# Mamba state-space layer and an attention layer with conditioning on batch groups

A Trainium2 kernel in raw Bass, and a series of changes to it. Each change is traced through the code, then its result is given.

The state-space part walks over groups of two batch rows, and each group has 64 units: four channel blocks of sixteen states. The Scalar engine writes decays into the four-slot PSUM ring `dA`, GpSimd writes inputs into the four-slot ring `dbu`, and the Vector engine scans each unit, in place for a "D" pair of states or into `hS` for a "G" pair. The Vector engine multiplies D pairs by C into `hC`, GpSimd multiplies G pairs in `hS` in place, and the Tensor engine accumulates both into `Y`, which `gate_y`, `turn_y` and `take_y` then move on to `yzF`. The list `SIDE` places the projections and the convolution at slots of the 64-slot body, in three PSUM banks used in turn. Every engine has its own instruction stream, and counted semaphores such as `scan_done`, `hcD_done`, `yP_done` and `zs_done` order accesses between streams.

## The inputs

The reference program's inputs, by name, type and shape:

~~~text
x: float32 [64, 128, 512]
cond_2048: float32 [64, 1024]
mask_BxS_ik0: int32 [64, 128]
L0_cond_ln_g: float32 [512]
L0_cond_ln_b: float32 [512]
L0_cond_ada_w: float32 [1536, 1024]
L0_cond_ada_b: float32 [1536]
L0_cond_in_proj_w: float32 [2048, 512]
L0_cond_conv_w: float32 [1024, 4]
L0_cond_conv_b: float32 [1024]
L0_cond_x_proj_w: float32 [96, 1024]
L0_cond_dt_proj_w: float32 [1024, 64]
L0_cond_dt_proj_b: float32 [1024]
L0_cond_A_log: float32 [1024, 16]
L0_cond_D_param: float32 [1024]
L0_cond_out_proj_w: float32 [512, 1024]
L1_cond_norm_scale: float32 [512]
L1_cond_norm_bias: float32 [512]
L1_cond_Wq: float32 [512, 512]
L1_cond_bq: float32 [512]
L1_cond_Wk: float32 [512, 512]
L1_cond_bk: float32 [512]
L1_cond_Wv: float32 [512, 512]
L1_cond_bv: float32 [512]
L1_cond_film_emb_W: float32 [1024, 1024]
L1_cond_film_emb_b: float32 [1024]
L1_cond_film_norm_scale: float32 [512]
L1_cond_film_norm_bias: float32 [512]
L1_cond_film_out_W: float32 [512, 512]
L1_cond_film_out_b: float32 [512]
~~~

## The kernel

This version passes the check below. Parts that the changes do not touch are left out, as marked.

~~~python
from contextlib import ExitStack
import concourse.bass as bass
from concourse import mybir
F32 = mybir.dt.float32
I32 = mybir.dt.int32
ALU = mybir.AluOpType
ACT = mybir.ActivationFunctionType
AX = mybir.AxisListType
P = 128
D = 512
DI = 1024
NST = 16
RANK = 64
TAPS = 4
COND = 1024
HD = 32
EPS = 1e-5
KD = D // P
KI = DI // P
GB = 2
GT = GB * P
UNITS = NST * 4
XD = RANK + 2 * NST
def wait(eng, sem, value):
    if isinstance(value, int) and value <= 0:
        return
    eng.wait_ge(sem, value)
def sp_wait(sp, sem, value):
    wait(sp, sem, value)
    sp.nop(nofuse=True)
KINDS = "GDGDDGDD"
D_PAIRS = [p for p, kind in enumerate(KINDS) if kind == "D"]
G_PAIRS = [p for p, kind in enumerate(KINDS) if kind == "G"]
ND, NGP = len(D_PAIRS), len(G_PAIRS)
D_ACC = [6, 10, 11, 15, 17]
G_ACC = [7, 12, 17]
G_LAG = 3
SIDE = [
    ("Z", 0, 0, [0, 0, 2, 2]),
    ("DT", 1, 0, [2]),
    ("Z", 1, 0, [3, 4, 5, 5]),
    ("XI", 2, 1, [7, 8, 8, 9]),
    ("O", 0, -1, [9, 10, 12, 13, 13, 14, 14, 15]),
    ("CV", 1, 1, [16, 16, 18, 18]),
    ("DT", 2, 0, [18]),
    ("XI", 3, 1, [19, 20, 20, 21]),
    ("O", 1, -1, [24, 24, 25, 25, 26, 27, 28, 29]),
    ("CV", 2, 1, [29, 30, 30, 32]),
    ("DT", 3, 0, [33]),
    ("CV", 3, 1, [33, 34, 34, 35]),
    ("Z", 2, 0, [37, 37, 39, 40]),
    ("Z", 3, 0, [40, 41, 41, 42]),
    ("XP", 0, 1, [44, 45, 45, 46]),
    ("XN", 0, 2, [48]),
    ("XN", 1, 2, [48]),
    ("DT", 0, 1, [50]),
    ("XI", 0, 2, [51, 52, 52, 53]),
    ("XI", 1, 2, [55, 56, 56, 57]),
    ("CV", 0, 2, [57, 58, 59, 60]),
]
BANKS = 3
SIGS = ("Z", "CV", "DT")
PARTS = {"Z": 4, "O": 8, "XI": 4, "CV": 4, "XP": 4, "DT": 1, "XN": 1}
Z_BLOCK = [(0, 0), (1, 0), (0, 1), (1, 1)]
A_AFTER = {"Z": 2, "CV": 2, "DT": 2, "XN": 2, "XI": 2, "XP": 2}
DT_COPY = 6
D_AFTER = {"Z": 4, "CV": 4, "DT": 4, "O": 2}
G_AFTER = {"O": 4}
YZ_AT = [18, 34, 50, 66]
YT_AT = [20, 36, 52, 68]
YF_AT = [22, 38, 54, 70]
DMM_AT = [6, 22, 38, 54]
Q_STATS, Q_AGGR, Q_RSTD, Q_NMR, Q_XHAT = 34, 35, 38, 40, 42
B_RING = 4
A_RING = 4
C_RING = 4
PAIRS = UNITS // 2
FAR = 1e30
def mamba(nc, ctx, NG, W, C, io):
    def sb(name, shape, dt=F32):
        return ctx.enter_context(nc.sbuf_tensor(name, shape, dt))
    def sem(name):
        return ctx.enter_context(nc.semaphore(name))
    x_in = sb("x_in", [P, GB, D])
    stats = sb("stats", [P, GB, 6])
    mv = sb("mv", [P, GB, 2])
    lnv = sb("lnv", [P, GB])
    rstd = sb("rstd", [P, GB])
    nmr = sb("nmr", [P, GB])
    xnF = [sb(f"xnF{i}", [P, KD, GT]) for i in range(2)]
    xin = [sb(f"xin{i}", [P, 2, GB, TAPS - 1 + P]) for i in range(2)]
    u = [sb(f"u{i}", [P, KI, GT]) for i in range(2)]
    tmp = [sb(f"tmp{i}", [P, D]) for i in range(2)]
    xd = sb("xd", [XD + 1, GT])
    dt = [sb(f"dt{i}", [P, 2, GT]) for i in range(2)]
    du = [sb(f"du{i}", [P, 2, GT]) for i in range(2)]
    bc = sb("bc", [P, 2, NST, GT])
    dbu = [sb(f"dbu{i}", [P, 2, 2, GT]) for i in range(B_RING)]
    hS = [sb(f"hS{i}", [P, 2, 2, GT]) for i in range(2)]
    hC = [sb(f"hC{i}", [P, 2, 2, GT]) for i in range(C_RING)]
    zs = sb("zs", [P, GB, D])
    yz = sb("yz", [P, GB, 2 * P])
    yzF = [[sb(f"yzF{j}{i}", [P, 2, GB, P]) for i in range(2 if j < 2 else 1)] for j in range(4)]
    gb = sb("gb", [P, D])
    xres = sb("xres", [P, D])
    bank = [ctx.enter_context(nc.psum_tensor(f"side{i}", [P, 512], F32)) for i in range(BANKS)]
    dA = ctx.enter_context(nc.psum_tensor("dA", [P, A_RING, 2, GT], F32))
    Y = ctx.enter_context(nc.psum_tensor("Y", [P, GB, 2 * P], F32))
    x_loaded, xres_loaded, gate_loaded, x1_stored, b_stored = (
        sem(n) for n in ("x_loaded", "xres_loaded", "gate_loaded", "x1_stored", "b_stored"))
    b_loaded = [sem(f"b_loaded{k}") for k in range(4)]
    c_loaded = [sem(f"c_loaded{k}") for k in range(4)]
    init_done, dA_ready, dbu_ready, scan_done, hcD_done, hcP_done, yD_done, yP_done = (
        sem(n) for n in ("init_done", "dA_ready", "dbu_ready", "scan_done", "hcD_done", "hcP_done", "yD_done", "yP_done"))
    bn_done, stats_done, lnv_done, rstd_done, neg_done, nmr_done, xhat_done = (
        sem(n) for n in ("bn_done", "stats_done", "lnv_done", "rstd_done", "neg_done", "nmr_done", "xhat_done"))
    filled = {k: sem("filled_" + k) for k in PARTS}
    xn_done, xin_done, u_done, xd_done, dt_done, zs_done, og_done = (
        sem(n) for n in ("xn_done", "xin_done", "u_done", "xd_done", "dt_done", "zs_done", "og_done"))
    step0, step1, sig_done = ({k: sem(f"{s}_{k}") for k in SIGS} for s in ("step0", "step1", "sig"))
    du_done, dtc_done, dmm_done, yz_done, yt_done, yzf_done, x1_done = (
        sem(n) for n in ("du_done", "dtc_done", "dmm_done", "yz_done", "yt_done", "yzf_done", "x1_done"))
    PER_GROUP = {"Z": 4, "XN": 2, "XI": 4, "CV": 4, "XP": 1, "DT": 4, "O": 2}
    EMPTIED = {"Z": zs_done, "XN": xn_done, "XI": xin_done, "CV": u_done, "XP": xd_done, "DT": dtc_done, "O": og_done}
    def nth(kind, j, g):
        return g * PER_GROUP[kind] + (j + 1)
    def inside(at, d):
        return 0 <= at + d < NG
    def side_at(at):
        return [(kind, j, d, slots) for kind, j, d, slots in SIDE if inside(at, d)]
    def sigs_at(at):
        return [(kind, j, d) for kind, j, d, _ in side_at(at) if kind in SIGS]
    FIRST = -2
    side_base = {at: sum(len(side_at(i)) for i in range(FIRST, at)) for at in range(FIRST, NG + 1)}
    sig_base = {at: sum(len(sigs_at(i)) for i in range(FIRST, at)) for at in range(FIRST, NG + 1)}
    def earlier(back, c, at, g, listed):
        own = listed(at)
        i, a = c - back, at
        while i < 0:
            a -= 1
            if a < FIRST:
                return None
            i += len(listed(a))
        kind, j, d = listed(a)[i][:3]
        return kind, j, g + (d + a - at)
    def bank_freed(eng, g, q):
        old, go = (q - A_RING, g) if q >= A_RING else (q - A_RING + UNITS, g - 1)
        j, p = old // NST, old % NST // 2
        if KINDS[p] == "D":
            wait(eng, hcD_done, go * 4 * ND + (j * ND + D_PAIRS.index(p) + 1))
        else:
            wait(eng, scan_done, go * UNITS + (old + 1))
# ... lines 153 to 162 left out
    def _(sp):
        def load_b(sp, g, k):
            sp_wait(sp, dbu_ready, g * PAIRS - 8 + 2 * (k + 1))
            sp.dma_start(bc[:, 0, 4 * k:4 * k + 4, :], io["b"][4 * k:4 * k + 4, :].partition_broadcast(P)).then_inc(b_loaded[k], 16)
        def load_c(sp, g, k):
            sp_wait(sp, hcD_done, g * 4 * ND - ND + sum(i <= 2 * k + 1 for i in D_PAIRS))
            sp_wait(sp, hcP_done, g * 4 * NGP - NGP + sum(i <= 2 * k + 1 for i in G_PAIRS))
            sp.dma_start(bc[:, 1, 4 * k:4 * k + 4, :],
                         io["b"][NST + 4 * k:NST + 4 * k + 4, :].partition_broadcast(P)).then_inc(c_loaded[k], 16)
        def residual(sp, gq, b):
            n = gq * GB + b
            sp_wait(sp, x1_done, n)
            sp.dma_start(gb[:, :], io["gate"][bass.ds(n, 1), :].rearrange("b d -> (b d)").partition_broadcast(P)).then_inc(gate_loaded, 16)
            sp_wait(sp, x1_stored, n * 16)
            sp.dma_start(xres[:, :], io["x"][bass.ds(n, 1), :, :].rearrange("b t d -> (b t) d")).then_inc(xres_loaded, 16)
        def keep(sp, gq, b):
            n = gq * GB + b
            sp_wait(sp, x1_done, n + 1)
            sp.dma_start(io["x1"][bass.ds(n, 1), :, :].rearrange("b t d -> (b t) d"), xres[:, :]).then_inc(x1_stored, 16)
        def body(g, at):
            ge, gp, gq = g + 2, g + 1, g - 1
            if inside(at, 2):
                sp_wait(sp, filled["XN"], ge * 2)
                sp.dma_start(x_in[:, :, :], io["x"][bass.ds(ge * GB, GB), :, :].rearrange("b t d -> t b d")).then_inc(x_loaded, 16)
            if inside(at, 0):
                load_c(sp, g, 3)
            if inside(at, -1):
                for b in range(GB):
                    residual(sp, gq, b)
                    keep(sp, gq, b)
            if inside(at, 1):
                sp_wait(sp, xd_done, gp + 1)
                for k in range(4):
                    sp_wait(sp, b_loaded[k], 16 * gp)
                    sp_wait(sp, c_loaded[k], 16 * gp)
                sp.dma_start(io["b"], xd[RANK:XD, :]).then_inc(b_stored, 16)
                sp_wait(sp, b_stored, 16 * gp + 16)
                load_b(sp, gp, 0)
                load_b(sp, gp, 1)
                load_c(sp, gp, 0)
                load_b(sp, gp, 2)
                load_c(sp, gp, 1)
                load_b(sp, gp, 3)
                load_c(sp, gp, 2)
        over_groups(sp, body)
        sp.wait_ge(x1_stored, 16 * NG * GB)
    @block.tensor
    def _(pe):
        def accumulate(src):
            for n in range(2):
                for k in range(2):
                    for b in range(GB):
                        last = pe.matmul(Y[:, b, k * P:(k + 1) * P], src[:, n, k, b * P:(b + 1) * P], C["ident"][:, :],
                                         start=False, stop=False, is_transpose=True, skip_group_check=True)
            return last
        def vector_pair(g, j, m):
            i = j * ND + m
            wait(pe, hcD_done, g * 4 * ND + (i + 1))
            accumulate(hC[i % C_RING]).then_inc(yD_done, 1)
        def gpsimd_pair(g, j, m):
            i = j * NGP + m
            wait(pe, hcP_done, g * 4 * NGP + (i + 1))
            accumulate(hS[i % 2]).then_inc(yP_done, 1)
        def skip_term(g, j, par):
            wait(pe, yzf_done, g * 4 + j)
            wait(pe, u_done, g * 4 + (j + 1))
            for b in range(GB):
                for k in range(2):
                    last = pe.matmul(Y[:, b, k * P:(k + 1) * P], u[par][:, 2 * j + k, b * P:(b + 1) * P],
                                     W["skip"][:, 2 * j + k, :], start=(b == 0 and k == 0), stop=False, skip_group_check=True)
            last.then_inc(dmm_done, 1)
        def turn_y(g, j):
            wait(pe, yz_done, g * 4 + (j + 1))
            out = Y[:, :, :].rearrange("p b c -> p (b c)")
            for k in range(2):
                for b in range(GB):
                    s = (k * GB + b) * P
                    last = pe.transpose(out[:, s:s + P], yz[:, b, k * P:(k + 1) * P], C["ident"][:, :])
            last.then_inc(yt_done, 1)
        def piece(kind, j, out, part, own, par):
            half, two = part // 2, (2 * (part % 2), 2 * (part % 2) + 1)
            if kind == "Z":
                b, hf = Z_BLOCK[j]
                last = pe.matmul(out[:, :], xnF[par][:, part, b * P:(b + 1) * P],
                                 W["in"][:, part, DI + hf * D:DI + (hf + 1) * D], start=(part == 0), stop=(part == KD - 1))
            elif kind == "O":
                if part == 0:
                    wait(pe, yzf_done, own * 4 + 4)
                last = pe.matmul(out[:, :], yzF[part // 2][par if part < 4 else 0][:, part % 2, j, :], W["out"][:, part, :], start=(part == 0), stop=(part == KI - 1))
            elif kind == "XN":
                wait(pe, xhat_done, own * GB + GB)
                for e in range(2):
                    for b in range(GB):
                        s, k = (e * GB + b) * P, 2 * j + e
                        last = pe.transpose(out[:, s:s + P], x_in[:, b, k * P:(k + 1) * P], C["ident"][:, :])
            elif kind == "XI":
                if part == 0:
                    wait(pe, xn_done, own * 2 + 2)
                e = 2 * j + half
                for k in two:
                    last = pe.matmul(out[:, half * GT:(half + 1) * GT], W["in"][:, k, e * P:(e + 1) * P],
                                     xnF[par][:, k, :], start=(k == 0), stop=(k == KD - 1))
            elif kind == "CV":
                if part == 0:
                    wait(pe, xin_done, own * 4 + (j + 1))
                e = 2 * j + half
                for t in two:
                    last = pe.matmul(out[:, half * GT:(half + 1) * GT].rearrange("p (b t) -> p b t", b=GB),
                                     W["conv"][:, e, t, :], xin[j % 2][:, half, :, t:t + P], start=(t == 0), stop=(t == TAPS - 1))
            elif kind == "XP":
                if part == 0:
                    wait(pe, u_done, own * 4 + 4)
                for k in (2 * part, 2 * part + 1):
                    last = pe.matmul(out[0:XD, 0:GT], W["x"][:, k, 0:XD], u[par][:, k, :], start=(k == 0), stop=(k == KI - 1))
            elif kind == "DT":
                wait(pe, xd_done, own + 1)
                for i in range(2):
                    e = 2 * j + i
                    last = pe.matmul(out[:, i * GT:(i + 1) * GT], W["dt"][:, e * P:(e + 1) * P], xd[:, :], start=True, stop=True)
            if part == PARTS[kind] - 1:
                last.then_inc(filled[kind], 1)
        def body(g, at):
            side = side_at(at)
            for q in range(UNITS):
                for j in range(4):
                    t = YT_AT[j]
                    if q == t % UNITS and inside(at, -(t // UNITS)):
                        turn_y(g - t // UNITS, j)
                for j in range(4):
                    if q == DMM_AT[j] and inside(at, 0):
                        skip_term(g, j, at % 2)
                for j in range(4):
                    for m in range(ND):
                        t = 16 * j + D_ACC[m]
                        if q == t % UNITS and inside(at, -(t // UNITS)):
                            vector_pair(g - t // UNITS, j, m)
                    for m in range(NGP):
                        t = 16 * j + G_ACC[m]
                        if q == t % UNITS and inside(at, -(t // UNITS)):
                            gpsimd_pair(g - t // UNITS, j, m)
                for c, (kind, j, d, slots) in enumerate(side):
                    for part in range(PARTS[kind]):
                        if q == slots[part]:
                            if part == 0:
                                old = earlier(BANKS, c, at, g, side_at)
                                if old:
                                    wait(pe, EMPTIED[old[0]], nth(*old))
                            piece(kind, j, bank[(side_base[at] + c) % BANKS], part, g + d, (at + d) % 2)
        pe.wait_ge(init_done, 6)
        over_groups(pe, body)
    @block.scalar
    def _(act):
        act.preload_act_table_set("natural_log_exp_and_others")
        act.wait_ge(init_done, 6)
        def decay(g, q, e):
            j, n = q // NST, q % NST
            last = act.activation(dA[:, q % A_RING, e, :], dt[j % 2][:, e, :], ACT.Exp, scale=C["A"][:, 2 * j + e, n:n + 1])
            if e == 1:
                last.then_inc(dA_ready, 1)
        def simple(kind, j, src, own, par):
            wait(act, filled[kind], nth(kind, j, own))
            if kind == "XN":
                wait(act, filled["Z"], own * 4 - 4)
                for part in range(2):
                    for b in range(GB):
                        k, s = 2 * j + part, (part * GB + b) * P
                        last = act.activation(xnF[par][:, k, b * P:(b + 1) * P], src[:, s:s + P], ACT.Identity,
                                              scale=C["gm0"][:, bass.ds(own * GB + b, 1), k], bias=C["bm0"][:, bass.ds(own * GB + b, 1), k])
                last.then_inc(xn_done, 1)
            elif kind == "XI":
                wait(act, filled["CV"], own * 4 + (j - 1))
                act.activation(xin[j % 2][:, :, :, TAPS - 1:].rearrange("p e b t -> p (e b) t"),
                               src[:, :].rearrange("p (e b t) -> p (e b) t", e=2, b=GB), ACT.Copy).then_inc(xin_done, 1)
            elif kind == "XP":
                wait(act, b_stored, 16 * own)
                act.activation(xd[0:XD, :], src[0:XD, 0:GT], ACT.Copy).then_inc(xd_done, 1)
        def staged(kind, j, stage, src, t, own, old):
            if stage == 0:
                wait(act, filled[kind], nth(kind, j, own))
                if old:
                    wait(act, EMPTIED[old[0]], nth(*old))
                if kind == "Z":
                    act.activation(t[:, :], src[:, :], ACT.Exp, scale=-1.0).then_inc(step0[kind], 1)
                elif kind == "CV":
                    for e in range(2):
                        last = act.activation(t[:, e * GT:(e + 1) * GT], src[:, e * GT:(e + 1) * GT], ACT.Exp, scale=-1.0,
# ... lines 349 to 352 left out
            elif stage == 1:
                wait(act, step0[kind], nth(kind, j, own))
                if kind == "DT":
                    act.activation(t[:, :], t[:, :], ACT.Exp, scale=-1.0).then_inc(step1[kind], 1)
                else:
                    act.activation(t[:, :], t[:, :], ACT.Ln, bias=1.0).then_inc(step1[kind], 1)
            else:
                wait(act, step1[kind], nth(kind, j, own))
                if kind == "DT":
                    act.activation(t[:, :], t[:, :], ACT.Ln, bias=1.0).then_inc(sig_done[kind], 1)
                else:
                    act.activation(t[:, :], t[:, :], ACT.Exp, scale=-1.0).then_inc(sig_done[kind], 1)
        def copy_dt(j, src, own):
            wait(act, du_done, own * 4 + (j + 1))
            wait(act, dA_ready, own * UNITS + 16 * (j - 1))
            act.activation(dt[j % 2][:, :, :].rearrange("p e (b t) -> p (e b) t", b=GB)[:, :, 1:P],
                           src[:, :].rearrange("p (e t) -> p e t", t=P)[:, :, 1:P], ACT.Copy).then_inc(dtc_done, 1)
        def take_y(g, j, par):
            wait(act, yt_done, g * 4 + (j + 1))
            wait(act, filled["O"], (g - 1) * 2 if j < 2 else g * 2)
            act.activation(yzF[j][par if j < 2 else 0][:, :, :, :].rearrange("p k b t -> p (k b t)"),
                           Y[:, :, :].rearrange("p b c -> p (b c)"), ACT.Copy).then_inc(yzf_done, 1)
        def work(at, off):
            side, s = [], 0
            for c, (kind, j, d, slots) in enumerate(side_at(at)):
                side.append((kind, j, d, slots[-1], (side_base[at] + c) % BANKS, s if kind in SIGS else None, off))
                s += kind in SIGS
            return side
        def body(g, at):
            late = [(e, at - 1, g - 1) for e in (work(at - 1, UNITS) if at > FIRST else [])]
            side = late + [(e, at, g) for e in work(at, 0)]
            def stages(q, stage, later):
                for (kind, j, d, end, bk, s, off), of, go in side:
                    if kind in SIGS and q == end + A_AFTER[kind] + later - off:
                        staged(kind, j, stage, bank[bk], tmp[(sig_base[of] + s) % 2], go + d, earlier(2, s, of, go, sigs_at))
            for q in range(UNITS):
                if inside(at, 0):
                    bank_freed(act, g, q)
                    if q % NST == 0:
                        wait(act, dtc_done, g * 4 + (q // NST + 1))
                    decay(g, q, 0)
                stages(q, 2, 2)
                if inside(at, 0):
                    decay(g, q, 1)
                stages(q, 1, 1)
                stages(q, 0, 0)
                for (kind, j, d, end, bk, s, off), of, go in side:
                    if kind == "DT" and q == end + DT_COPY - off:
                        copy_dt(j, bank[bk], go + d)
                    if kind in ("XN", "XI", "XP") and q == end + A_AFTER[kind] - off:
                        simple(kind, j, bank[bk], go + d, (of + d) % 2)
                for j in range(4):
                    t = YF_AT[j]
                    if q == t % UNITS and inside(at, -(t // UNITS)):
                        take_y(g - t // UNITS, j, (at - t // UNITS) % 2)
                if inside(at, 2) and q == Q_RSTD:
                    wait(act, stats_done, g + 3)
                    act.activation(lnv[:, :], mv[:, :, 1], ACT.Ln, bias=C["eps"][:, 0:1]).then_inc(lnv_done, 1)
                    wait(act, lnv_done, g + 3)
                    act.activation(rstd[:, :], lnv[:, :], ACT.Exp, scale=-0.5).then_inc(rstd_done, 1)
                if inside(at, 2) and q == Q_NMR:
                    wait(act, rstd_done, g + 3)
                    act.activation(mv[:, :, 0], mv[:, :, 0], ACT.Copy, scale=-1.0).then_inc(neg_done, 1)
                    wait(act, neg_done, g + 3)
                    for b in range(GB):
                        last = act.activation(nmr[:, b:b + 1], mv[:, b, 0:1], ACT.Copy, scale=rstd[:, b:b + 1])
                    last.then_inc(nmr_done, 1)
                if inside(at, 2) and q == Q_XHAT:
                    wait(act, nmr_done, g + 3)
                    for b in range(GB):
                        act.activation(x_in[:, b, :], x_in[:, b, :], ACT.Identity, scale=rstd[:, b:b + 1],
                                       bias=nmr[:, b:b + 1]).then_inc(xhat_done, 1)
        over_groups(act, body)
    @block.vector
    def _(dve):
        for i in range(2):
            dve.memset(dt[i][:, :, :].rearrange("p e (b t) -> p (e b) t", b=GB)[:, :, 0:1], FAR).then_inc(init_done, 1)
            dve.memset(xin[i][:, :, :, 0:TAPS - 1], 0.0).then_inc(init_done, 1)
        dve.memset(xd[XD:XD + 1, :], 1.0).then_inc(init_done, 1)
        dve.memset(W["dt"][RANK:XD, :], 0.0).then_inc(init_done, 1)
        dve.wait_ge(init_done, 6)
        def readout(g, j, m):
            p, i = D_PAIRS[m], j * ND + m
            n, k = 2 * p, 2 * p % A_RING
            wait(dve, scan_done, g * UNITS + (16 * j + n + 2))
            if j == 0:
                wait(dve, c_loaded[p // 2], 16 * g + 16)
            wait(dve, yD_done, g * 4 * ND + (i - C_RING + 1))
            dve.tensor_tensor(hC[i % C_RING][:, :, :, :], dA[:, k:k + 2, :, :],
                              bc[:, 1, n:n + 2, :].unsqueeze(2).broadcast_to([P, 2, 2, GT]), ALU.mult).then_inc(hcD_done, 1)
        def gate_y(g, j):
            wait(dve, yP_done, g * 4 * NGP + NGP * (j + 1))
            wait(dve, yD_done, g * 4 * ND + ND * (j + 1))
            wait(dve, zs_done, g * 4 + 2 * (j // 2 + 1))
            wait(dve, yt_done, g * 4 + j)
            s = (j % 2) * 2 * P
            dve.tensor_tensor(yz[:, :, :], Y[:, :, :], zs[:, :, s:s + 2 * P], ALU.mult).then_inc(yz_done, 1)
        def side_dve(kind, j, src, t, own, par):
            if kind in SIGS:
                wait(dve, sig_done[kind], nth(kind, j, own))
            else:
                wait(dve, filled[kind], nth(kind, j, own))
            if kind == "Z":
                b, hf = Z_BLOCK[j]
                wait(dve, yz_done, own * 4 + 2 * hf)
                dve.tensor_tensor(zs[:, b, :], src[:, :], t[:, :], ALU.mult).then_inc(zs_done, 1)
            elif kind == "O":
                wait(dve, gate_loaded, own * 32 + 16 * (j + 1))
                dve.tensor_tensor(gb[:, :], src[:, :], gb[:, :], ALU.mult).then_inc(og_done, 1)
            elif kind == "CV":
                wait(dve, dmm_done, own * 4 - 8 + (j + 1))
                wait(dve, filled["XP"], own - 1)
                for e in range(2):
                    last = dve.scalar_tensor_tensor(u[par][:, 2 * j + e, :], src[:, e * GT:(e + 1) * GT],
# ... lines 467 to 469 left out
            elif kind == "DT":
                dve.scalar_tensor_tensor(src[:, :], src[:, :], 0.0, t[:, :], ALU.max, ALU.add).then_inc(dt_done, 1)
                wait(dve, dt_done, own * 4 + (j + 1))
                wait(dve, dbu_ready, own * PAIRS + 8 * (j - 1))
                dve.tensor_tensor(du[j % 2][:, :, :].rearrange("p e t -> p (e t)"), src[:, :],
                                  u[par][:, 2 * j:2 * j + 2, :].rearrange("p e t -> p (e t)"), ALU.mult).then_inc(du_done, 1)
        def work(at, off):
            side, s = [], 0
            for c, (kind, j, d, slots) in enumerate(side_at(at)):
                side.append((kind, j, d, slots[-1], (side_base[at] + c) % BANKS, s if kind in SIGS else 0, off))
                s += kind in SIGS
            return side
        def body(g, at):
            late = [(e, at - 1, g - 1) for e in (work(at - 1, UNITS) if at > FIRST else [])]
            side = late + [(e, at, g) for e in work(at, 0)]
            for q in range(UNITS):
                j, n = q // NST, q % NST
                if inside(at, 2) and q == Q_AGGR:
                    wait(dve, bn_done, g * GB + 3 * GB)
                if inside(at, 0):
                    wait(dve, dA_ready, g * UNITS + (q + 1))
                    wait(dve, dbu_ready, g * PAIRS + (q // 2 + 1))
                    p, half = n // 2, n % 2
                    if KINDS[p] == "D":
                        out = dA[:, q % A_RING, :, :]
                    else:
                        i = j * NGP + G_PAIRS.index(p)
                        if half == 0:
                            wait(dve, yP_done, g * 4 * NGP + (i - 1))
                        out = hS[i % 2][:, half, :, :]
                    dve.tensor_tensor_scan(out.rearrange("p e t -> p (e t)"), dA[:, q % A_RING, :, :].rearrange("p e t -> p (e t)"),
                                           dbu[(q // 2) % B_RING][:, q % 2, :, :].rearrange("p e t -> p (e t)"),
                                           0.0, ALU.mult, ALU.add).then_inc(scan_done, 1)
                    if KINDS[p] == "D" and half == 1:
                        readout(g, j, D_PAIRS.index(p))
                for j in range(4):
                    t = YZ_AT[j]
                    if q == t % UNITS and inside(at, -(t // UNITS)):
                        gate_y(g - t // UNITS, j)
                if inside(at, 2) and q == Q_STATS:
                    wait(dve, x_loaded, g * 16 + 48)
                    for b in range(GB):
                        dve.bn_stats(stats[:, b, :], x_in[:, b, :]).then_inc(bn_done, 1)
                if inside(at, 2) and q == Q_AGGR:
                    for b in range(GB):
                        last = dve.bn_aggr(mv[:, b, :], stats[:, b, :])
                    last.then_inc(stats_done, 1)
                for (kind, j, d, end, bk, s, off), of, go in side:
                    if kind in D_AFTER and q == end + D_AFTER[kind] - off:
                        side_dve(kind, j, bank[bk], tmp[(sig_base[of] + s) % 2], go + d, (of + d) % 2)
        over_groups(dve, body)
    @block.gpsimd
    def _(gps):
        def scale_b(g, p):
            j, n = p // 8, 2 * (p % 8)
            wait(gps, scan_done, g * UNITS + 2 * (p - B_RING + 1))
            if p < 8 and p % 2 == 0:
                wait(gps, b_loaded[p // 2], 16 * g + 16)
            if p % 8 == 0:
                wait(gps, du_done, g * 4 + (j + 1))
            gps.tensor_tensor(dbu[p % B_RING][:, :, :, :], du[j % 2][:, :, :].unsqueeze(1).broadcast_to([P, 2, 2, GT]),
                              bc[:, 0, n:n + 2, :].unsqueeze(2).broadcast_to([P, 2, 2, GT]), ALU.mult).then_inc(dbu_ready, 1)
        def readout(g, j, m):
            p, i = G_PAIRS[m], j * NGP + m
            n = 2 * p
            wait(gps, scan_done, g * UNITS + (16 * j + n + 2))
            if j == 0:
                wait(gps, c_loaded[p // 2], 16 * g + 16)
            h = hS[i % 2][:, :, :, :]
            gps.tensor_tensor(h, h, bc[:, 1, n:n + 2, :].unsqueeze(2).broadcast_to([P, 2, 2, GT]), ALU.mult).then_inc(hcP_done, 1)
        def body(g, at):
            for p in range(PAIRS):
                if inside(at, 0):
                    scale_b(g, p)
                for j in range(4):
                    for m in range(NGP):
                        t = 8 * j + G_PAIRS[m] + G_LAG
                        if p == t % PAIRS and inside(at, -(t // PAIRS)):
                            readout(g - t // PAIRS, j, m)
                for kind, j, d, slots in SIDE:
                    if kind == "O" and (slots[-1] + G_AFTER[kind]) // 2 + 2 == p and inside(at, d):
                        n = (g + d) * GB + j
                        wait(gps, og_done, n + 1)
                        wait(gps, xres_loaded, n * 16 + 16)
                        gps.tensor_tensor(xres[:, :], xres[:, :], gb[:, :], ALU.add).then_inc(x1_done, 1)
        over_groups(gps, body)
def attention(nc, ctx, NG, C, io):
    def sb(name, shape, dt=F32):
        return ctx.enter_context(nc.sbuf_tensor("p3_" + name, shape, dt))
    def sem(name):
        return ctx.enter_context(nc.semaphore(name))
    MASKED = -3.0e38
    NH = D // HD
# ... lines 563 to 593 left out
    banks = [[ctx.enter_context(nc.psum_tensor(f"pair{i}{b}", [P, 512], F32)) for b in range(2)] for i in range(4)]
# ... lines 595 to 598 left out
    s = {n: sem("p3_" + n) for n in names}
    f = {n: sem("p3_filled_" + n) for n in ("XN", "K", "V", "Q", "ET", "QT", "AT", "Y", "HT", "F")}
    def over_groups(eng, body):
        def peeled(g):
            body(g, g + 2 < NG, 0 <= g + 1 < NG, 0 <= g < NG, 0 <= g - 1)
# ... lines 604 to 620 left out
        def body(g, S, A, B, Cc):
            sg, a, c = g + 2, g + 1, g - 1
            if S:
                sp_wait(sp, s["ln1_done"], sg * GB)
                sp.dma_start(x_in[:, :, :], io["x1"][bass.ds(sg * GB, GB), :, :].rearrange("b t d -> t b d")).then_inc(s["x_loaded"], 16)
            if isinstance(g, int) and g == -2:
                load_weights()
            if A:
                sp_wait(sp, s["mask_done"], a)
                sp.dma_start(mask_i[:, :].rearrange("p (b t) -> p b t", b=GB),
                             io["mask"][bass.ds(a * GB, GB), :].partition_broadcast(P)).then_inc(s["mask_loaded"], 16)
            if Cc:
                sp_wait(sp, s["out_stored"], c * 16)
                sp.dma_start(xr[:, :, :], io["x1"][bass.ds(c * GB, GB), :, :].rearrange("b t d -> t b d")).then_inc(s["xr_loaded"], 16)
                sp_wait(sp, s["f_done"], c * GB + GB)
                sp.dma_start(io["out"][bass.ds(c * GB, GB), :, :].rearrange("b t d -> t b d"), xr[:, :, :]).then_inc(s["out_stored"], 16)
# ... lines 637 to 639 left out
    def _(pe):
        ident = C["ident"][:, :]
        def turn(out, src):
            for k in range(KD):
                last = pe.transpose(out[:, k * P:(k + 1) * P], src[:, k * P:(k + 1) * P], ident)
            return last
        def product(out, lhs, w):
            for k in range(KD):
                last = pe.matmul(out[:, :], lhs(k), w[:, k, :], start=(k == 0), stop=(k == KD - 1))
            return last
        def body(g, S, A, B, Cc):
            a, c = g + 1, g - 1
# ... lines 652 to 658 left out
            if A:
                for j in range(2):
                    wait(pe, s["ln1_done"], a * 2 + 2)
                    wait(pe, s["q_emptied"], a * 2 + (j - 1))
                    for e in range(2):
                        for b in range(GB):
                            o, k = (e * GB + b) * P, 2 * j + e
                            last = pe.transpose(banks[1][j][:, o:o + P], xhat[:, b, k * P:(k + 1) * P], ident)
                    last.then_inc(f["XN"], 1)
            if B:
                for b in range(GB):
# ... lines 670 to 699 left out
            def values(b):
                wait(pe, s["qF_done"], a * 2 + (b - 1))
                product(banks[2][b], lambda k: xnF[:, k, b * P:(b + 1) * P], wv).then_inc(f["V"], 1)
            def queries(b):
                wait(pe, s["k_emptied"], a * 2 + (b + 1))
                product(banks[1][b], lambda k: xnF[:, k, b * P:(b + 1) * P], wq).then_inc(f["Q"], 1)
            def film_product(b):
                wait(pe, s["hF_done"], c * 2 + (b + 1))
                product(banks[0][b], lambda k: hF[:, b, k * P:(k + 1) * P], wo).then_inc(f["F"], 1)
# ... lines 709 to 729 left out
    def _(act):
        act.preload_act_table_set("natural_log_exp_and_others")
        def body(g, S, A, B, Cc):
# ... lines 733 to 737 left out
            if A:
                if isinstance(g, int) and g == -1:
                    act.wait_ge(s["w_in"], 16 * 11)
                for j in range(2):
                    wait(act, f["XN"], a * 2 + (j + 1))
                    wait(act, f["Q"], a * 2)
                    for e in range(2):
# ... lines 745 to 790 left out
    def _(dve):
        def by_head(t):
            return t.rearrange("p (h e) -> p h e", e=HD)
        def body(g, S, A, B, Cc):
            sg, a, c = g + 2, g + 1, g - 1
# ... lines 796 to 814 left out
            if A:
                wait(dve, s["mask_done"], a + 1)
                for j in range(2):
# ... lines 818 to 826 left out
                    dve.tensor_reduce(km, k_e[:, 2 * j:2 * j + 2, :].rearrange("p k (b t) -> p (k b) t", b=GB), AX.X,
                                      ALU.max).then_inc(s["kmax_r"], 1)
                    wait(dve, s["kmax_r"], a * 2 + (j + 1))
                    dve.tensor_scalar(km, km, -1.0, None, ALU.mult).then_inc(s["kneg_done"], 1)
            def values(b):
                wait(dve, f["V"], a * 2 + (b + 1))
                dve.tensor_tensor(v[:, b, :], banks[2][b][:, :], bv[:, :], ALU.add).then_inc(s["v_done"], 1)
# ... lines 834 to 868 left out
            if S:
                wait(dve, f["XN"], sg * 2)
                wait(dve, s["rstd_a"], sg + 1)
                for b in range(GB):
                    dve.tensor_scalar(xhat[:, b, :], x_in[:, b, :], mv[:, b, 0:1], rstd[:, 1, b:b + 1], ALU.subtract,
                                      ALU.mult).then_inc(s["ln1_done"], 1)
            def result(b):
                wait(dve, f["F"], c * 2 + (b + 1))
                wait(dve, s["xb_done"], c * 2 + (b + 1))
                dve.tensor_tensor(xr[:, b, :], banks[0][b][:, :], xr[:, b, :], ALU.add).then_inc(s["f_done"], 1)
            def queries(b):
                wait(dve, f["Q"], a * 2 + (b + 1))
                dve.tensor_tensor(q[:, b, :], banks[1][b][:, :], bq[:, :], ALU.add).then_inc(s["q_emptied"], 1)
                wait(dve, s["q_emptied"], a * 2 + (b + 1))
                dve.tensor_reduce(qmax[:, b, :], by_head(q[:, b, :]), AX.X, ALU.max).then_inc(s["qmax_done"], 1)
            if Cc:
                result(0)
# ... lines 886 to 891 left out
            def sum_queries(b):
                wait(dve, s["qe_done"], a * 2 + (b + 1))
                dve.tensor_reduce(qsum[:, b, :], by_head(q[:, b, :]), AX.X, ALU.add).then_inc(s["qsum_r"], 1)
# ... lines 895 to 904 left out
        def body(g, S, A, B, Cc):
            a, c = g + 1, g - 1
            if Cc:
                wait(gps, s["xr_loaded"], c * 16 + 16)
                for b in range(GB):
                    gps.tensor_tensor(xr[:, b, :], xr[:, b, :], bo[:, :], ALU.add).then_inc(s["xb_done"], 1)
                for b in range(GB):
                    wait(gps, s["hsig_done"], c * 2 + (b + 1))
                    wait(gps, f["F"], c * 2 + (b - 1))
                    gps.tensor_tensor(hF[:, b, :], hp[:, b, :], ht[:, b, :], ALU.mult).then_inc(s["hF_done"], 1)
            if A:
                for j in range(2):
                    wait(gps, s["rk_done"], a + 1)
                    blk = k_e[:, 2 * j:2 * j + 2, :].rearrange("p k (b t) -> p (k b) t", b=GB)
                    r = ksum[:, 2 * j:2 * j + 2, :].rearrange("p k b -> p (k b)").unsqueeze(2).broadcast_to([P, 4, P])
                    gps.tensor_tensor(blk, blk, r, ALU.mult).then_inc(s["es_done"], 1)
                for b in range(GB):
                    wait(gps, s["qmax_done"], a * 2 + (b + 1))
                    blk = q[:, b, :].rearrange("p (h e) -> p h e", e=HD)
                    gps.tensor_tensor(blk, blk, qmax[:, b, :].unsqueeze(2).broadcast_to([P, NH, HD]), ALU.subtract).then_inc(s["qsub_done"], 1)
        over_groups(gps, body)
def setup(nc, ctx, NB, W, C, io):
    def sb(name, shape, dt=F32):
        return ctx.enter_context(nc.sbuf_tensor(name, shape, dt))
    def sem(name):
        return ctx.enter_context(nc.semaphore(name))
    KC = COND // P
# ... lines 932 to 941 left out
    ps = [ctx.enter_context(nc.psum_tensor(f"mod{i}", [P, 512], F32)) for i in range(8)]
# ... lines 943 to 948 left out
    LN_G, LN_B, SHIFT, SCALE, F_SCALE, F_SHIFT, F_G, F_B = range(8)
# ... lines 950 to 977 left out
    def _(act):
        act.preload_act_table_set("natural_log_exp_and_others")
        act.wait_ge(cond_in, 16)
        act.activation(ec[:, :, :], cT[:, :, :], ACT.Exp, scale=-1.0).then_inc(silu_e, 1)
        act.wait_ge(weights_in, 16 * (7 + KD))
        act.activation(C["A"][:, :, :], C["A"][:, :, :], ACT.Exp).then_inc(a_exp, 1)
# ... lines 984 to 998 left out
    def _(dve):
# ... lines 1000 to 1036 left out
        dve.wait_ge(a_exp, 1)
        dve.tensor_scalar(C["A"][:, :, :], C["A"][:, :, :], 1e-26, -1.0, ALU.max, ALU.mult)
    @block.gpsimd
    def _(gps):
        gps.memset(mod[:, :, :], 0.0).then_inc(cleared, 1)
def program(nc, io, NB):
    NG = NB // GB
    with ExitStack() as all_parts:
        def const(stack, where, name, shape):
            where[name] = stack.enter_context(nc.sbuf_tensor("c_" + name, shape, F32))
        C, W = {}, {}
# ... lines 1048 to 1063 left out
def arrays_of(inputs):
    import numpy as np
    def T(a):
        return np.ascontiguousarray(np.asarray(a).T)
    def col(v):
        v = np.asarray(v)
        return np.ascontiguousarray(v.reshape(-1, P).T)
    i = {k: np.asarray(v) for k, v in inputs.items()}
    L0, L1 = "L0_cond_", "L1_cond_"
    ada_b, film_b = i[L0 + "ada_b"], i[L1 + "film_emb_b"]
    heads = np.kron(np.eye(P // HD, dtype=np.float32), np.ones((HD, HD), np.float32))
    return {
        "x": i["x"], "condT": T(i["cond_2048"]), "mask": i["mask_BxS_ik0"],
        "adaT": T(i[L0 + "ada_w"]), "filmW": i[L1 + "film_emb_W"],
# ... lines 1078 to 1090 left out
def kernel(**inputs):
# ... lines 1092 to 1097 left out
    NB = arrays["in_x"].shape[0]
    io = {k[3:]: nc.dram_tensor(k, v.shape, _mybir.dt.from_np(v.dtype), kind="ExternalInput").ap() for k, v in arrays.items()}
    io["gate"] = nc.dram_tensor("gate_scratch", (NB, D), F32, kind="Internal").ap()
    io["b"] = nc.dram_tensor("b_scratch", (2 * NST, GT), F32, kind="Internal").ap()
    io["x1"] = nc.dram_tensor("x1_scratch", (NB, P, D), F32, kind="Internal").ap()
    io["out"] = nc.dram_tensor("out_0", (NB, P, D), F32, kind="ExternalOutput").ap()
    program(nc, io, NB)
    r = _run(nc, [arrays], core_ids=[0])
    return r.results[0]["out_0"]
~~~

## The check

Each version is built for the chip and then run in the instruction-level simulator with its race detector on. The run must end, and the outputs must be finite and agree with the reference within bounds. A version can fail by a data race (a PSUM bank conflict among them), a semaphore race, a deadlock, NaN or inf, wrong values, a read of memory that it has not written, or a refusal by the build. The simulator fills memory that was never written with NaN and refuses most reads of bytes that still belong to an earlier tile.

## Change 1, to the kernel above

~~~diff
--- before.py
+++ after.py
@@ -28,12 +28,16 @@
 def sp_wait(sp, sem, value):
     wait(sp, sem, value)
     sp.nop(nofuse=True)
-KINDS = "GDGDDGDD"
+def slot_free(i, ring, n):
+    if i >= ring:
+        return i - ring + 1
+    return max(k for k in range(n) if k % ring == i) + 1 - n
+KINDS = "GGDGDGDD"
 D_PAIRS = [p for p, kind in enumerate(KINDS) if kind == "D"]
 G_PAIRS = [p for p, kind in enumerate(KINDS) if kind == "G"]
 ND, NGP = len(D_PAIRS), len(G_PAIRS)
-D_ACC = [6, 10, 11, 15, 17]
-G_ACC = [7, 12, 17]
+D_ACC = [8, 11, 15, 17]
+G_ACC = [7, 10, 14, 17]
 G_LAG = 3
 SIDE = [
     ("Z", 0, 0, [0, 0, 2, 2]),
@@ -73,7 +77,8 @@
 Q_STATS, Q_AGGR, Q_RSTD, Q_NMR, Q_XHAT = 34, 35, 38, 40, 42
 B_RING = 4
 A_RING = 4
-C_RING = 4
+C_RING = 3
+S_RING = 3
 PAIRS = UNITS // 2
 FAR = 1e30
 def mamba(nc, ctx, NG, W, C, io):
@@ -96,7 +101,7 @@
     du = [sb(f"du{i}", [P, 2, GT]) for i in range(2)]
     bc = sb("bc", [P, 2, NST, GT])
     dbu = [sb(f"dbu{i}", [P, 2, 2, GT]) for i in range(B_RING)]
-    hS = [sb(f"hS{i}", [P, 2, 2, GT]) for i in range(2)]
+    hS = [sb(f"hS{i}", [P, 2, 2, GT]) for i in range(S_RING)]
     hC = [sb(f"hC{i}", [P, 2, 2, GT]) for i in range(C_RING)]
     zs = sb("zs", [P, GB, D])
     yz = sb("yz", [P, GB, 2 * P])
@@ -222,7 +227,7 @@
         def gpsimd_pair(g, j, m):
             i = j * NGP + m
             wait(pe, hcP_done, g * 4 * NGP + (i + 1))
-            accumulate(hS[i % 2]).then_inc(yP_done, 1)
+            accumulate(hS[i % S_RING]).then_inc(yP_done, 1)
         def skip_term(g, j, par):
             wait(pe, yzf_done, g * 4 + j)
             wait(pe, u_done, g * 4 + (j + 1))
@@ -437,7 +442,7 @@
             wait(dve, scan_done, g * UNITS + (16 * j + n + 2))
             if j == 0:
                 wait(dve, c_loaded[p // 2], 16 * g + 16)
-            wait(dve, yD_done, g * 4 * ND + (i - C_RING + 1))
+            wait(dve, yD_done, g * 4 * ND + slot_free(i, C_RING, 4 * ND))
             dve.tensor_tensor(hC[i % C_RING][:, :, :, :], dA[:, k:k + 2, :, :],
                               bc[:, 1, n:n + 2, :].unsqueeze(2).broadcast_to([P, 2, 2, GT]), ALU.mult).then_inc(hcD_done, 1)
         def gate_y(g, j):
@@ -495,8 +500,8 @@
                     else:
                         i = j * NGP + G_PAIRS.index(p)
                         if half == 0:
-                            wait(dve, yP_done, g * 4 * NGP + (i - 1))
-                        out = hS[i % 2][:, half, :, :]
+                            wait(dve, yP_done, g * 4 * NGP + slot_free(i, S_RING, 4 * NGP))
+                        out = hS[i % S_RING][:, half, :, :]
                     dve.tensor_tensor_scan(out.rearrange("p e t -> p (e t)"), dA[:, q % A_RING, :, :].rearrange("p e t -> p (e t)"),
                                            dbu[(q // 2) % B_RING][:, q % 2, :, :].rearrange("p e t -> p (e t)"),
                                            0.0, ALU.mult, ALU.add).then_inc(scan_done, 1)
@@ -535,7 +540,7 @@
             wait(gps, scan_done, g * UNITS + (16 * j + n + 2))
             if j == 0:
                 wait(gps, c_loaded[p // 2], 16 * g + 16)
-            h = hS[i % 2][:, :, :, :]
+            h = hS[i % S_RING][:, :, :, :]
             gps.tensor_tensor(h, h, bc[:, 1, n:n + 2, :].unsqueeze(2).broadcast_to([P, 2, 2, GT]), ALU.mult).then_inc(hcP_done, 1)
         def body(g, at):
             for p in range(PAIRS):
~~~

The change makes four pairs per sixteen states run on each of the Vector and GpSimd engines, moves the accumulate slots, sets `hC` and `hS` to three slots each, and computes their waits with `slot_free`. Two things are to be checked: whether `slot_free` names the last reader of each slot across a group boundary, and whether every awaited `yP_done` count is reachable under the new `G_ACC`.

For `i >= ring`, `slot_free` returns `i - ring + 1`, the count that includes the accumulate of pair `i - 3`. For the first three pairs it takes the last pair below 16 with the same remainder: 15 for slot 0, 13 for slot 1, 14 for slot 2, giving 0, -2 and -1. Added to `g * 16`, these are exactly those pairs' accumulates in group `g - 1`. Scan, readouts and accumulates all index by the same rings, and six 4 KiB buffers stay six.

G pairs are scanned at slots 0, 2, 6 and 10 of each sixteen. Slot 10 awaits the accumulate at Tensor slot 7, whose `readout` at GpSimd step 3 needs units 0 and 1. Inside a group, slots 0, 2 and 6 await those at slots 10, 14 and 17 of the sixteen before.

At a group's start, slots 2 and 6 await pairs 13 and 14, and slot 0 awaits pair 15, accumulated at Tensor slot 1. That needs GpSimd's `readout` at step 0, which awaits `scan_done` of `g * 64 - 4`, behind a `scale_b` that awaits `g * 64 - 6`. Tensor's D pair ahead of it needs the readout at Vector slot 63. None of these needs the waiting scan, so every count is reached.

Verdict: it passes the check.

Result: the version passed the check.

## Change 2, to the kernel above

~~~diff
--- before.py
+++ after.py
@@ -322,7 +322,6 @@
         def simple(kind, j, src, own, par):
             wait(act, filled[kind], nth(kind, j, own))
             if kind == "XN":
-                wait(act, filled["Z"], own * 4 - 4)
                 for part in range(2):
                     for b in range(GB):
                         k, s = 2 * j + part, (part * GB + b) * P
~~~

The change removes the Scalar engine's wait on `filled["Z"]` before the `XN` step writes `xnF[par]`. Two things are to be checked: whether the remaining wait on `filled["XN"]` implies that every `Z` matmul reading the old contents of `xnF[par]` has finished, and whether the `XI` matmuls that read those contents have finished by then too.

`XN` in body `g` belongs to group `own = g + 2`, and its parity selects the `xnF` buffer that group `own - 2` used. That group's `Z` pieces have `d` of 0, so they run in this same body, the last at `("Z", 3, 0, [40, 41, 41, 42])`. The `XN` transposes stand at slot 48, later in the Tensor stream. The Trainium skill's "TensorE: Matmul & The Clock Gate" states that matmuls start and complete in program order. The increment of `filled["XN"]` rides on the last transpose of its piece, so the awaited `own * 2 + (j + 1)` implies that all four `Z` pieces have been read.

The `XI` pieces of group `own - 2` come from two older bodies: pieces 0 and 1 have `d` of 2 and run in body `own - 4`, pieces 2 and 3 have `d` of 1 and run in body `own - 3`, ending at slots 9 and 21. All of them precede body `own - 2` in the Tensor stream, so the same count covers them. `piece` reads `xnF` only for `Z` and `XI`, so no reader is left unordered.

Verdict: it passes the check.

Result: the version passed the check.

## Change 3, on top of change 1

~~~diff
--- before.py
+++ after.py
@@ -442,7 +442,7 @@
             wait(dve, scan_done, g * UNITS + (16 * j + n + 2))
             if j == 0:
                 wait(dve, c_loaded[p // 2], 16 * g + 16)
-            wait(dve, yD_done, g * 4 * ND + slot_free(i, C_RING, 4 * ND))
+            wait(dve, yD_done, g * 4 * ND + (i - C_RING + 1))
             dve.tensor_tensor(hC[i % C_RING][:, :, :, :], dA[:, k:k + 2, :, :],
                               bc[:, 1, n:n + 2, :].unsqueeze(2).broadcast_to([P, 2, 2, GT]), ALU.mult).then_inc(hcD_done, 1)
         def gate_y(g, j):
~~~

The change replaces `slot_free` with `i - C_RING + 1` in the `yD_done` wait of the Vector engine's `readout`. Two things are to be checked: whether the last accumulate from each `hC` slot is complete before the next group's first readouts overwrite it, and whether every `yD_done` count now awaited is reached without the Tensor engine needing that same readout.

A group has 16 D pairs on three `hC` slots, so the last users are pair 15 in slot 0, 13 in slot 1 and 14 in slot 2. The new formula awaits `g * 16` minus 2, minus 1 and minus 0 for pairs 0, 1 and 2. Slots 1 and 2 need 14 and 15 accumulates of the previous group and get 15 and 16. Slot 0 needs 16, and its own wait shows only 14.

`D_PAIRS[0]` is 2, so that readout stands at Vector slot 5. `gate_y(g - 1, 3)` stands at slot `66 % 64`, which is 2, in the same stream, and awaits `yD_done` of `(g - 1) * 16 + 16`. The Vector stream has passed it before slot 5, so pair 15 has been accumulated.

Pair 2, at slot 13, awaits the previous pair 15, accumulated at Tensor slot 1 after the readout at slot 63. Later readouts await pair `i - 3`: slot 15 awaits Tensor slot 8, whose own readout is at slot 5, and slots 5, 9 and 13 await the previous sixteen's slots 11, 15 and 17. None of these accumulates needs the readout that awaits it.

Verdict: it passes the check.

Result: the version passed the check.

## Change 4, on top of change 2

~~~diff
--- before.py
+++ after.py
@@ -49,14 +49,14 @@
     ("DT", 3, 0, [33]),
     ("CV", 3, 1, [33, 34, 34, 35]),
     ("Z", 2, 0, [37, 37, 39, 40]),
-    ("Z", 3, 0, [40, 41, 41, 42]),
-    ("XP", 0, 1, [44, 45, 45, 46]),
-    ("XN", 0, 2, [48]),
-    ("XN", 1, 2, [48]),
+    ("XP", 0, 1, [41, 41, 42, 42]),
+    ("XN", 0, 2, [46]),
+    ("XN", 1, 2, [46]),
+    ("Z", 3, 0, [46, 47, 48, 48]),
     ("DT", 0, 1, [50]),
-    ("XI", 0, 2, [51, 52, 52, 53]),
-    ("XI", 1, 2, [55, 56, 56, 57]),
-    ("CV", 0, 2, [57, 58, 59, 60]),
+    ("XI", 0, 2, [50, 51, 51, 52]),
+    ("XI", 1, 2, [53, 53, 56, 56]),
+    ("CV", 0, 2, [57, 57, 58, 59]),
 ]
 BANKS = 3
 SIGS = ("Z", "CV", "DT")
~~~

The change reorders the end of `SIDE`, so that `XP` and both `XN` pieces precede the last `Z` piece, and shifts several slots. Two things are to be checked: whether the last `Z` matmuls finish reading `xnF` before the `XN` step overwrites that buffer, and whether the Vector engine issues that piece's `zs_done` increment before a `gate_y` that waits for it.

`XN` in body `g` writes for group `g + 2`, into the `xnF` buffer that group `g`'s `Z` pieces read. Both `XN` pieces are now listed at slot 46 ahead of `("Z", 3, 0, [46, 47, 48, 48])`, so their transposes and `filled["XN"]` increments precede every matmul of that `Z` piece in the Tensor stream. In the version it starts from, `simple` awaits only `filled["XN"]` for `XN`.

`Z_BLOCK[3]` is `(1, 1)`, so the piece reads the `b = 1` half of each `xnF` chunk. At slot 46 + 2 = 48 the Scalar engine writes `b = 0` and then `b = 1` of chunk 0. No semaphore places that second write after the `Z` matmuls, so it can overwrite data they still have to read: a data race.

There is a second fault. The `Z` piece's `zs_done` falls at Vector slot 48 + 4 = 52, yet `gate_y(g, 2)` at slot 50 awaits `g * 4 + 4`, so Vector would stall. The race is met first: Scalar's `bank_freed` at slot 48 asks only for the readout at Vector slot 45, and a stall shows only when the machine has gone quiet.

Verdict: it fails with a data race.

Result: the version failed with a data race.

~~~text
RaceCondition: Single-core race (core 0)
WRITE(xnF0) without proper synchronization with prior op READ(xnF0) which is PE instruction #433, but this WRITE is only synchronized with PE instructions through #428.
Prior Instruction I-1319 :  PE Matmult wait:S[xd_done]>=2 out=[dt.float32@side1_set:[[512, 128], [1, 512]]] in=[dt.float32@c_in_w_set+1536:[[8192, 128], [1, 512]], dt.float32@xnF0_set+128:[[1024, 128], [1, 128]]] start_tensor_calc=True stop_tensor_calc=False tile_size=(128, 128) tile_position=(0, 0) 
Current Instruction I-4378 : ACT Activation out=[dt.float32@xnF0_set+128:[[1024, 128], [1, 128]]] in=[dt.float32@side2_set+128:[[512, 128], [1, 128]], dt.float32@c_bm0_set+20:[[256, 128], [4, 1]], dt.float32@c_gm0_set+20:[[256, 128], [4, 1]], 0] func=ActivationFunctionType.Identity 
  F
~~~

## Change 5, to the kernel above

~~~diff
--- before.py
+++ after.py
@@ -49,8 +49,8 @@
     ("DT", 3, 0, [33]),
     ("CV", 3, 1, [33, 34, 34, 35]),
     ("Z", 2, 0, [37, 37, 39, 40]),
-    ("Z", 3, 0, [40, 41, 41, 42]),
-    ("XP", 0, 1, [44, 45, 45, 46]),
+    ("XP", 0, 1, [41, 41, 42, 42]),
+    ("Z", 3, 0, [44, 45, 45, 46]),
     ("XN", 0, 2, [48]),
     ("XN", 1, 2, [48]),
     ("DT", 0, 1, [50]),
~~~

The change swaps `XP` and the last `Z` piece in `SIDE`, giving `XP` slots 41 to 42 and `Z` slots 44 to 46. Two things are to be checked: whether `XP` finds `u` complete and its bank emptied at the earlier slots, and whether the Vector engine issues the last `zs_done` increment before any `gate_y` that waits for it.

`XP` at slot 41 awaits `u_done` of `own * 4 + 4`; the last `CV` piece ends at slot 35 and Vector handles it at slot 39. The entry three places before `XP` is now `("DT", 3, 0, [33])`, whose bank is released by `dtc_done` from `copy_dt` at Scalar slot 33 + 6 = 39. Both come ahead of slot 41, so this place holds.

`zs_done` is incremented only by Vector's `Z` step, four slots after a piece ends. Pieces 0, 1 and 2 end at slots 2, 5 and 40 and are handled at 6, 9 and 44, so the count in group 0 is 3. Piece 3 now ends at 46 and is handled at slot 50. `YZ_AT[2]` is also 50, and in Vector's `body` the `gate_y` loop stands before the side loop.

So `gate_y(0, 2)` awaits `2 * (2 // 2 + 1)`, which is 4, and the fourth increment lies behind that wait in the same stream. Vector never passes. Tensor's `DT` at slot 50 needs the bank of this `Z` piece, three entries back, and GpSimd needs scans that no longer come. The kernel deadlocks.

Verdict: it deadlocks.

Result: the version deadlocked.

~~~text
DeadlockException: Deadlock detected!
simulate(): machine quiescent with 9 timeline(s) still parked — deadlock:
  Core 0: DVE waits for an instruction of its own.
  The program has branches, so an instruction said to be still to come may never run.
  Core 0: DVE is stuck at I-6797 (EventSemaphore, just before kernel.py:449): zs_done (Sem163) is 3 and must be >= 4. DVE I-6801 (TensorTensor, kernel.py:458) would add 1, but comes 3 instructions after this wait, on the same engine; 20 more instructions would add to it.
  Core 0: ACT is stuck at I-4408 (EventSemaphore, just before kernel.py:352): filled_DT (Sem156) is 4 and must be >= 5. PE I-1353 (Matmult, kernel.py:281) would add 1, but comes 2 instructions after I-1351, where PE is stuck; 19 more instructions would add to it.
[cut]
~~~

## Change 6, on top of change 3

~~~diff
--- before.py
+++ after.py
@@ -500,7 +500,7 @@
                     else:
                         i = j * NGP + G_PAIRS.index(p)
                         if half == 0:
-                            wait(dve, yP_done, g * 4 * NGP + slot_free(i, S_RING, 4 * NGP))
+                            wait(dve, yP_done, g * 4 * NGP + (i - S_RING + 1))
                         out = hS[i % S_RING][:, half, :, :]
                     dve.tensor_tensor_scan(out.rearrange("p e t -> p (e t)"), dA[:, q % A_RING, :, :].rearrange("p e t -> p (e t)"),
                                            dbu[(q // 2) % B_RING][:, q % 2, :, :].rearrange("p e t -> p (e t)"),
~~~

The change replaces `slot_free` with `i - S_RING + 1` in the `yP_done` wait before a scan writes `hS`. Two things are to be checked: whether the previous group's last accumulate from an `hS` slot is complete before the next group's scan writes that slot, and whether the GpSimd `readout` of the slot's earlier pair is also ordered before that write.

With 16 G pairs on three slots, slot 0 is last used by pair 15 of a group. Pair 0 of the next group is scanned into `hS[0]` at Vector slot 0, and its wait is now `g * 16 + (0 - 3 + 1)`, that is `g * 16 - 2`. Accumulates complete in pair order, so the count shows pairs 0 to 13 only. Pair 15 is accumulated at slot 48 + 17 = 65, slot 1 of the next body, so its read is not covered. The `gate_y` wait for all sixteen stands at Vector slot 2, behind this scan.

GpSimd's `readout` of pair 15 has `t = 8 * 3 + 5 + 3 = 32`, step 0 of the next body, directly after `scale_b(g, 0)`. The scan also awaits `dbu_ready` of `g * 32 + 1`, which is that `scale_b` and ends one instruction short of the `readout`.

Nothing therefore orders the in-place product in `hS[0]` before the scan's write to `hS[0]`. The two engines can write the buffer together, and pair 15's states can be lost before Tensor reads them: a data race.

Verdict: it fails with a data race.

Result: the version failed with a data race.

~~~text
RaceCondition: Single-core race (core 0)
WRITE(hS0) without proper synchronization with prior op WRITE(hS0) which is Pool instruction #55, but this WRITE is only synchronized with Pool instructions through #54.
Prior Instruction I-9189 :  PL TensorTensor wait:S[scan_done]>=R[Pool_tmp_9186] out=[dt.float32@hS0_set:[[1024, 128], [1, 1024]]] in=[dt.float32@hS0_set:[[1024, 128], [1, 1024]], dt.float32@bc_set+6656:[[8192, 128], [256, 2], [0, 2], [1, 256]]] op=AluOpType.mult  update:S[hcP_done]++1
[cut]
~~~
